# A change to a kernel

A Trainium2 kernel in Tile for eight cores. Each change is traced through the code before it is run; then its result is given, and at the end why.

## The inputs

From the reference program:

~~~python
kernel_name = 'mk_decoder_postln_d1_seqx_r4_c6a8c0'
~~~

The reference program's inputs, by name, type and shape, before any split over the cores:

~~~text
x: bfloat16 [16, 128, 256]
ctx_1024: bfloat16 [16, 128, 256]
L0_attn_w_q: bfloat16 [256, 1024]
L0_attn_w_k: bfloat16 [256, 1024]
L0_attn_w_v: bfloat16 [256, 1024]
L0_attn_w_o: bfloat16 [1024, 256]
L0_xattn_Wq: bfloat16 [256, 1024]
L0_xattn_Wk: bfloat16 [256, 1024]
L0_xattn_Wv: bfloat16 [256, 1024]
L0_xattn_Wo: bfloat16 [1024, 256]
L0_ffn_router_kernel_DE: bfloat16 [256, 8]
L0_ffn_kernel_gating_EDF: bfloat16 [8, 256, 512]
L0_ffn_kernel_up_EDF: bfloat16 [8, 256, 512]
L0_ffn_kernel_down_EFD: bfloat16 [8, 512, 256]
~~~

## The kernel

This version passes the check below.

~~~python
import ml_dtypes
import numpy as np
from concourse import mybir
from concourse.libnrt import get_dma_mask_from_physical, logical_to_physical_core_id, PhysicalAddress
BF = mybir.dt.bfloat16
HF = mybir.dt.float16
F32 = mybir.dt.float32
ALU = mybir.AluOpType
ACTF = mybir.ActivationFunctionType
BIG = 1.0e30
SHARD = ("core_a", "core_b", "hbm")
ORDER = """
tin 0@P0; tinE 0@A; Q 0@P0; K 0 0@P1; QE 0@A; K 0 2@P2; KE 0 0@A; Q 2@P0; KE 0 2@A; V 0 0 0@P1; QE 2@A;
V 0 1 0@P2; VE 0 0 0@A; S 0 0 0@P03; S 0 1 0@P45; VE 0 1 0@A; M 0 0 0 1@D; K 0 6@P1; M 0 1 0 0@D; K 0 4@P2;
KE 0 6@A; V 0 1 1@P3; M 0 1 0 1@D; KE 0 4@A; Q 6@P1; VE 0 1 1@A; M 0 0 0 0@D; Q 4@P5; QE 6@A; MM 0 1 0@D;
tin 1@P0; MM 0 0 0@D; QE 4@A; T 0 1 0@P1; V 0 0 1@P3; tinE 1@D; TE 0 1 0@A; T 0 0 0@P5; S 0 0 1@P02;
VE 0 0 1@A; TE 0 0 0@D; ST 0 0 0@P51; M 0 0 1 1@D; S 0 1 1@P34; X 0 0 0 0@A; M 0 0 1 0@D; ST 0 1 0@P67;
X 0 0 0 1@A; M 0 1 1 1@D; K 1 4@P5; X 0 1 0 0@A; MM 0 0 1@D; AV 0 0 0@P10; KE 1 4@A; M 0 1 1 0@D; T 0 0 1@P6;
K 1 0@P4; TE 0 0 1@A; X 0 1 0 1@A; N 0 0 0@D; ST 0 0 1@P36; KE 1 0@A; AV 0 1 0@P75; X 0 0 1 0@A; MM 0 1 1@D;
V 1 0 0@P0; N 0 1 0@D; X 0 0 1 1@A; T 0 1 1@P3; OT 0 0 0@P1; VE 1 0 0@A; AV 0 0 1@P64; OTE 0 0 0@D;
TE 0 1 1@A; OT 0 1 0@P5; N 0 0 1@D; ST 0 1 1@P30; OTE 0 1 0@A; V 1 0 1@P1; X 0 1 1 1@A; X 0 1 1 0@A;
OT 0 0 1@P4; VE 1 0 1@D; V 1 1 0@P0; OTE 0 0 1@A; AV 0 1 1@P36; VE 1 1 0@A; O 0 0@P4; N 0 1 1@D; OT 0 1 1@P3;
LN 0 0@D; V 1 1 1@P6; OTE 0 1 1@A; K 1 2@P0; PW 0 0@G; VE 1 1 1@A; O 0 1@P3; KE 1 2@A; HI 0 0@D; LO 0 0@A;
X1T 0@P0; K 1 6@P6; LN 0 1@D; X1E 0@A; LOS 0 0@G; XQ 0 4@P0; KE 1 6@A; PW 0 1@G; XQ 0 0@P4; XQE 0 4@A;
HI 0 1@D; XQE 0 0@A; S 1 0 1@P06; X1T 1@P1; LO 0 1@A; M 1 0 1 0@D; S 1 0 0@P45; X1E 1@A; LOS 0 1@G;
M 1 0 0 0@D; XQ 1 0@P1; M 1 0 1 1@D; XQ 1 4@P0; XQE 1 0@A; M 1 0 0 1@D; T 1 0 1@P6; XQE 1 4@A; S 1 1 0@P14;
TE 1 0 1@A; T 1 0 0@P5; M 1 1 0 1@D; S 1 1 1@P03; TE 1 0 0@A; ST 1 0 1@P67; M 1 1 1 0@D; ST 1 0 0@P45;
X 1 0 1 0@A; M 1 1 1 1@D; X 1 0 1 1@A; M 1 1 0 0@D; T 1 1 1@P3; X 1 0 0 0@A; AV 1 0 1@P76; TE 1 1 1@D;
T 1 1 0@P1; X 1 0 0 1@A; ST 1 1 1@P30; N 1 0 1@D; TE 1 1 0@A; AV 1 0 0@P54; X 1 1 1 1@A; ST 1 1 0@P12;
N 1 0 0@D; X 1 1 1 0@A; OT 1 0 1@P0; X 1 1 0 0@A; AV 1 1 1@P36; OTE 1 0 1@D; X 1 1 0 1@A; OT 1 0 0@P4;
N 1 1 1@D; OTE 1 0 0@A; AV 1 1 0@P20; TL@A; O 1 0@P4; N 1 1 0@D; OT 1 1 0@P0; LN 1 0@D; OT 1 1 1@P2;
OTE 1 1 0@A; OTE 1 1 1@D; PW 1 0@G; O 1 1@P2; HI 1 0@D; LO 1 0@A; X2T 0 0@P0; LN 1 1@D; LOS 1 0@G; X2E 0 0@A;
GG 0 6@P0; PW 1 1@G; GU 0 6@P4; SI 0 6@A; HI 1 1@D; GG 0 0@P3; MU 0 6@D; X2T 1 0@P0; LO 1 1@A; GG 0 2@P6;
X2E 1 0@A; LOS 1 1@D; GU 0 2@P4; SI 0 0@A; SI 0 2@A; GG 1 4@P0; GG 1 6@P3; MU 0 2@D; SI 1 4@A; X2T 1 1@P6;
GG 0 4@P2; SI 1 6@A; X2E 1 1@D; GU 0 4@P6; SI 0 4@A; X2T 0 1@P3; R 1@P4; MU 0 4@D; DD 0 6@P2; X2E 0 1@A;
R 0@P3; R1 1@D; GG 1 3@P0; R1 0@D; GG 0 3@P6; R2 1@A; SI 1 3@A; R2b 1@D; GG 0 7@P3; R2 0@A; SI 0 3@A;
GU 0 7@P0; R2b 0@D; R3 1@A; SI 0 7@A; GG 1 5@P6; R3b 1@D; GG 1 0@P3; R3 0@A; SI 1 5@A; GU 1 0@P4; MU 0 7@D;
SI 1 0@A; GU 0 3@P6; R3b 0@D; DD 0 7@P0; MU 0 3@D; GG 0 1@P3; AC 0 7@D; DD 0 3@P6; SI 0 1@A; AC 0 6@D;
GU 0 1@P0; MU 1 0@D; GU 1 3@P3; MU 0 1@D; DD 1 0@P4; MU 1 3@D; GG 1 7@P0; AC 0 3@D; GU 1 7@P3; SI 1 7@A;
AC 1 0@D; DD 1 3@P6; MU 1 7@D; GG 0 5@P0; AC 1 3@D; DD 1 7@P3; SI 0 5@A; GU 0 5@P6; AC 1 7@D; GU 0 0@P0;
MU 0 5@D; GU 1 4@P3; MU 0 0@D; DD 0 5@P6; MU 1 4@D; DD 0 0@P0; AC 0 5@D; DD 1 4@P3; AC 0 0@D; DD 0 4@P6;
AC 1 4@D; DD 0 2@P0; AC 0 4@D; DD 0 1@P3; AC 0 2@D; GU 1 5@P6; AC 0 1@D; GG 1 1@P0; FL 0@D; GG 1 2@P3;
SI 1 1@A; MU 1 5@D; FP 0@G; GU 1 6@P4; SI 1 2@A; DD 1 5@P6; FM 0@D; MU 1 6@D; GU 1 2@P3; AC 1 5@D; GU 1 1@P0;
MU 1 2@D; DD 1 6@P6; MU 1 1@D; DD 1 2@P3; AC 1 6@D; DD 1 1@P0; AC 1 2@D; AC 1 1@D; FL 1@D; FP 1@G; FM 1@D;
"""
def input_shard_spec():
    return {"x": (SHARD, None, None), "ctx_1024": (SHARD, None, None)}
def _consts():
    pos = np.arange(128)
    cls = (pos // 64) * 4 + pos % 4
    ok = (cls[:, None] // 4 == cls[None] // 4) | (cls[:, None] % 4 == cls[None] % 4)
    onehot = (np.arange(8)[:, None] == cls[None]).astype(np.float32)
    dis = np.zeros((8, 128), np.float32)
    for c in range(8):
        rep = np.where(cls == c)[0][0]
        dis[c] = np.where(ok[rep], 0.0, -BIG)
    ident = np.eye(128, dtype=np.float32)
    nm = np.zeros((128, 128), np.float32)
    ma = np.zeros((128, 128), np.float32)
    sel = np.zeros((128, 8, 128), np.float32)
    for base in (0, 64):
        nm[:, base + 16 : base + 24] = dis.T
        ma[base + 16 : base + 24] = dis
        for p in range(8):
            sel[base + p, p] = -1.0
            sel[base + 16 : base + 24, p] = onehot
    head = np.concatenate([ident, nm, ma], axis=1)
    return head.astype(ml_dtypes.bfloat16), sel.reshape(128, 1024).astype(ml_dtypes.bfloat16)
def kernel(tc, ins, outs):
    nc = tc.nc
    out = outs[0]
    head_np, sel_np = _consts()
    head_d = nc.inline_tensor(head_np, name="c_head")
    sel_d = nc.inline_tensor(sel_np, name="c_sel")
    import contextlib
    with contextlib.ExitStack() as st:
        pool = st.enter_context(tc.sbuf_pool(name="main", bufs=1))
        ring = st.enter_context(tc.sbuf_pool(name="ring", bufs=1))
        psF = st.enter_context(tc.psum_pool(name="psF", bufs=1))
        x_sb = pool.tile([128, 2, 256], BF, name="x_sb")
        c_sb = pool.tile([128, 2, 256], BF, name="c_sb")
        head = pool.tile([128, 384], BF, name="head")
        sel = pool.tile([128, 8, 128], BF, name="sel")
        wq = pool.tile([128, 2, 1024], BF, name="wq")
        wk = pool.tile([128, 2, 1024], BF, name="wk")
        wv = pool.tile([128, 2, 1024], BF, name="wv")
        wo = pool.tile([128, 8, 256], BF, name="wo")
        xwq = pool.tile([128, 2, 1024], BF, name="xwq")
        xwk = pool.tile([128, 2, 1024], BF, name="xwk")
        xwv = pool.tile([128, 2, 1024], BF, name="xwv")
        xwo = pool.tile([128, 8, 256], BF, name="xwo")
        wr = pool.tile([128, 2, 8], BF, name="wr")
        wg = [pool.tile([128, 2, 512], BF, name=f"wg{e}") for e in range(8)]
        wu = [pool.tile([128, 2, 512], BF, name=f"wu{e}") for e in range(8)]
        wd = [pool.tile([128, 4, 256], BF, name=f"wd{e}") for e in range(8)]
        def kview(name, h=None):
            a = ins[name]
            a = a[:, :] if h is None else a[:, h * 512 : (h + 1) * 512]
            return a.rearrange("(k p) n -> p k n", p=128)
        nc.sync.dma_start(out=x_sb[:], in_=ins["x"][:, :, :].rearrange("b t d -> t b d"))
        nc.scalar.dma_start(out=head[:], in_=head_d[:])
        for h in range(2):
            s = slice(h * 512, (h + 1) * 512)
            nc.sync.dma_start(out=wq[:, :, s], in_=kview("L0_attn_w_q", h))
            nc.sync.dma_start(out=wk[:, :, s], in_=kview("L0_attn_w_k", h))
            if h == 0:
                nc.sync.dma_start(out=sel[:], in_=sel_d[:].rearrange("p (a b) -> p a b", a=8))
            nc.sync.dma_start(out=wv[:, :, s], in_=kview("L0_attn_w_v", h))
        nc.sync.dma_start(out=c_sb[:], in_=ins["ctx_1024"][:, :, :].rearrange("b t d -> t b d"))
        nc.sync.dma_start(out=wo[:], in_=ins["L0_attn_w_o"][:, :].rearrange("(c p) n -> p c n", p=128))
        nc.sync.dma_start(out=xwk[:], in_=kview("L0_xattn_Wk"))
        nc.sync.dma_start(out=xwq[:], in_=kview("L0_xattn_Wq"))
        nc.sync.dma_start(out=xwv[:], in_=kview("L0_xattn_Wv"))
        nc.sync.dma_start(out=xwo[:], in_=ins["L0_xattn_Wo"][:, :].rearrange("(c p) n -> p c n", p=128))
        nc.sync.dma_start(out=wr[:], in_=ins["L0_ffn_router_kernel_DE"][:, :].rearrange("(k p) n -> p k n", p=128))
        for e in range(8):
            nc.sync.dma_start(out=wg[e][:], in_=ins["L0_ffn_kernel_gating_EDF"][e, :, :].rearrange("(k p) n -> p k n", p=128))
            nc.sync.dma_start(out=wu[e][:], in_=ins["L0_ffn_kernel_up_EDF"][e, :, :].rearrange("(k p) n -> p k n", p=128))
            nc.sync.dma_start(out=wd[e][:], in_=ins["L0_ffn_kernel_down_EFD"][e, :, :].rearrange("(c p) n -> p c n", p=128))
        identb = head[:, 0:128]
        nm0 = head[:, 128:256]
        ma = head[:, 256:384]
        identh = pool.tile([128, 128], HF, name="identh")
        nc.vector.tensor_copy(identh[:], identb)
        half = pool.tile([128, 1], F32, name="half")
        nc.gpsimd.memset(half[:], -0.5)
        nms = {}
        for a in range(2):
            for b in range(2):
                for g in range(2):
                    t = pool.tile([128, 128], BF, name=f"nm{a}{b}{g}")
                    nms[a, b, g] = t
                    if a == 0:
                        nc.gpsimd.tensor_copy(t[:], nm0)
                    else:
                        nc.gpsimd.memset(t[:], 0.0)
        every = pool.tile([128, 2, 7, 256], BF, name="every")
        nc.gpsimd.memset(every[:], 0.0)
        warm = pool.tile([128, 512], BF, name="warm")
        nc.vector.memset(warm[:], 0.0)
        def evac(eng, dst, src):
            if eng == "D":
                nc.vector.tensor_copy(dst, src)
            else:
                nc.scalar.copy(dst, src)
        def two(eng):
            return nc.vector if eng == "D" else nc.gpsimd
        qT = [pool.tile([128, 8, 256], HF, name=f"qT{a}") for a in range(2)]
        kT = [pool.tile([128, 8, 256], HF, name=f"kT{a}") for a in range(2)]
        va = [pool.tile([128, 2, 16, 65], HF, name=f"va{a}") for a in range(2)]
        for a in range(2):
            nc.gpsimd.memset(va[a][:, :, :, 64:65], 1.0)
        srcT = [pool.tile([128, 2, 256], BF, name=f"srcT{a}") for a in range(2)]
        o_sb = {}
        oT = {}
        for a in range(2):
            for b in range(2):
                o_sb[a, b] = pool.tile([128, 8, 2, 64], HF, name=f"osb{a}{b}")
                oT[a, b] = pool.tile([128, 8, 128], HF, name=f"oT{a}{b}")
        x1h = [pool.tile([128, 256], HF, name=f"x1h{b}") for b in range(2)]
        x1l = [pool.tile([128, 256], HF, name=f"x1l{b}") for b in range(2)]
        x1T = [pool.tile([128, 2, 128], HF, name=f"x1T{b}") for b in range(2)]
        x2h = [pool.tile([128, 256], HF, name=f"x2h{b}") for b in range(2)]
        x2l = [pool.tile([128, 256], HF, name=f"x2l{b}") for b in range(2)]
        x2T = [pool.tile([128, 2, 2, 128], HF, name=f"x2T{b}") for b in range(2)]
        w8 = [pool.tile([128, 8], F32, name=f"w8{b}") for b in range(2)]
        mine = [pool.tile([128, 256], BF, name=f"mine{b}") for b in range(2)]
        Wk, Wv, Wo = (wk, xwk), (wv, xwv), (wo, xwo)
        hi = (x1h, x2h)
        lo = (x1l, x2l)
        srcs = (x_sb, c_sb)
        ps = {}
        sb = {}
        count = {}
        spare = {}
        def fresh(shape, dt, kind):
            n = count[kind] = count.get(kind, -1) + 1
            return pool.tile(shape, dt, name=f"{kind}{n}")
        def slot(shape, dt, kind, key):
            if spare.get(kind):
                name = spare[kind].pop(0)
            else:
                n = count[kind] = count.get(kind, -1) + 1
                name = f"{kind}{n}"
            held[key] = (kind, name)
            sb[key] = pool.tile(shape, dt, name=name)
            return sb[key]
        def last(key):
            kind, name = held.pop(key)
            spare.setdefault(kind, []).append(name)
            return sb[key]
        held = {}
        class Ops:
            def tin(self, bk, eng, a):
                p = ps["tin", a] = bk([128, 2, 2, 128], BF)
                for k in range(2):
                    for b in range(2):
                        nc.tensor.transpose(p[:, k, b, :], srcs[a][:, b, k * 128 : (k + 1) * 128], identb)
            def tinE(self, bk, eng, a):
                evac(eng, srcT[a][:], ps["tin", a][:].rearrange("p k b t -> p k (b t)"))
            def proj(self, bk, w, a, c):
                p = bk([128, 2, 256])
                for j in range(2):
                    for k in range(2):
                        nc.tensor.matmul(
                            p[:, j, :], w[:, k, (c + j) * 128 : (c + j + 1) * 128], srcT[a][:, k, :],
                            start=(k == 0), stop=(k == 1),
                        )
                return p
            def Q(self, bk, eng, c):
                ps["q", c] = self.proj(bk, wq, 0, c)
            def QE(self, bk, eng, c):
                evac(eng, qT[0][:, c : c + 2, :], ps["q", c][:])
            def K(self, bk, eng, a, c):
                ps["k", a, c] = self.proj(bk, Wk[a], a, c)
            def KE(self, bk, eng, a, c):
                evac(eng, kT[a][:, c : c + 2, :], ps["k", a, c][:])
            def V(self, bk, eng, a, b, h):
                p = ps["v", a, b, h] = bk([128, 8, 64])
                for k in range(2):
                    nc.tensor.matmul(
                        p[:].rearrange("p a b -> p (a b)"), srcT[a][:, k, b * 128 : (b + 1) * 128],
                        Wv[a][:, k, h * 512 : (h + 1) * 512], start=(k == 0), stop=(k == 1),
                    )
            def VE(self, bk, eng, a, b, h):
                evac(eng, va[a][:, b, h * 8 : (h + 1) * 8, 0:64], ps["v", a, b, h][:])
            def X1T(self, bk, eng, b):
                p = ps["x1", b] = bk([128, 2, 128], HF)
                for k in range(2):
                    nc.tensor.transpose(p[:, k, :], x1h[b][:, k * 128 : (k + 1) * 128], identh[:])
            def X1E(self, bk, eng, b):
                evac(eng, x1T[b][:], ps["x1", b][:])
            def XQ(self, bk, eng, b, c):
                p = ps["xq", b, c] = bk([128, 4, 128])
                for j in range(4):
                    for k in range(2):
                        nc.tensor.matmul(
                            p[:, j, :], xwq[:, k, (c + j) * 128 : (c + j + 1) * 128], x1T[b][:, k, :],
                            start=(k == 0), stop=(k == 1),
                        )
            def XQE(self, bk, eng, b, c):
                evac(eng, qT[1][:, c : c + 4, b * 128 : (b + 1) * 128], ps["xq", b, c][:])
            def S(self, bk, eng, a, b, g):
                ts = slice(b * 128, (b + 1) * 128)
                p = ps["s", a, b, g] = [bk([128, 4, 128]) for _ in range(2)]
                for j in range(4):
                    for par in range(2):
                        r = slice(par * 64, par * 64 + 64)
                        nc.tensor.matmul(
                            p[par][:, j, :], qT[a][r, g * 4 + j, ts], kT[a][r, g * 4 + j, ts],
                            start=True, stop=True,
                        )
            def M(self, bk, eng, a, b, g, par):
                x = ps["s", a, b, g][par]
                if a == 1:
                    nc.vector.tensor_reduce(
                        nms[a, b, g][:, par * 64 + g * 4 : par * 64 + g * 4 + 4], x[:],
                        axis=mybir.AxisListType.X, op=ALU.max,
                    )
                    return
                if par == 0 or ("cm", b, g) not in sb:
                    sb.setdefault(("cm", b, g), fresh([128, 2, 4, 8], F32, "cm"))
                nc.vector.tensor_reduce(
                    sb["cm", b, g][:, par].rearrange("p h (s r) -> p (h s) r", s=2),
                    x[:].rearrange("p h (s j r) -> p (h s) r j", s=2, r=4),
                    axis=mybir.AxisListType.X, op=ALU.max,
                )
            def MM(self, bk, eng, a, b, g):
                cm = sb["cm", b, g][:].rearrange("p a h c -> p (a h) c")
                nc.vector.tensor_tensor(
                    cm, cm, nm0[:, 16:24].rearrange("p (o c) -> p o c", o=1).broadcast_to([128, 8, 8]), op=ALU.add
                )
                nc.vector.tensor_reduce(
                    nms[a, b, g][:].rearrange("p (a x) -> p a x", a=2)[:, :, g * 4 : g * 4 + 4],
                    sb["cm", b, g][:], axis=mybir.AxisListType.X, op=ALU.max,
                )
            def T(self, bk, eng, a, b, g):
                p = ps["t", a, b, g] = bk([128, 128], BF)
                nc.tensor.transpose(p[:], nms[a, b, g][:], identb)
            def TE(self, bk, eng, a, b, g):
                mt = sb["mt", a, b, g] = fresh([128, 128], BF, "mt")
                evac(eng, mt[:], ps["t", a, b, g][:])
            def ST(self, bk, eng, a, b, g):
                ts = slice(b * 128, (b + 1) * 128)
                mt = sb["mt", a, b, g]
                p = ps["st", a, b, g] = [bk([128, 4, 128]) for _ in range(2)]
                for j in range(4):
                    for acc in range(2):
                        for par in range(2):
                            r = slice(par * 64, par * 64 + 64)
                            if acc == 0:
                                nc.tensor.matmul(
                                    p[par][:, j, :], kT[a][r, g * 4 + j, ts], qT[a][r, g * 4 + j, ts],
                                    start=True, stop=False,
                                )
                            else:
                                nc.tensor.matmul(
                                    p[par][:, j, :], sel[r, g * 4 + j, :], mt[r, :], start=False, stop=True,
                                )
            def X(self, bk, eng, a, b, g, par):
                pT = slot([128, 4, 128], HF, "pT", ("p", a, b, g, par))
                nc.scalar.activation(pT[:], ps["st", a, b, g][par][:], ACTF.Exp, scale=0.125)
            def AV(self, bk, eng, a, b, g):
                p1 = bk([128, 65])
                po = bk([128, 7, 65])
                ps["av", a, b, g] = (p1, po)
                for h in (7, 0, 1, 2, 3, 4, 5, 6):
                    nc.tensor.matmul(
                        po[:, h, :] if h < 7 else p1[:], sb["p", a, b, g, h % 2][:, h // 2, :],
                        va[a][:, b, g * 8 + h, :], start=True, stop=True,
                    )
                for par in range(2):
                    last(("p", a, b, g, par))
            def N(self, bk, eng, a, b, g):
                p1, po = ps["av", a, b, g]
                rc = fresh([128, 8, 1], F32, "rc")
                ov = o_sb[a, b][:, g * 4 : g * 4 + 4, :, :].rearrange("p j a c -> p (j a) c")
                nc.vector.reciprocal(rc[:, 7], p1[:, 64:65])
                nc.vector.reciprocal(rc[:, 0:7], po[:, :, 64:65])
                nc.vector.tensor_scalar_mul(ov[:, 7], p1[:, 0:64], rc[:, 7])
                nc.vector.tensor_tensor(
                    ov[:, 0:7], po[:, :, 0:64], rc[:, 0:7].broadcast_to([128, 7, 64]), op=ALU.mult,
                )
            def OT(self, bk, eng, a, b, g):
                p = ps["ot", a, b, g] = bk([128, 4, 128], HF)
                for j in range(4):
                    nc.tensor.transpose(
                        p[:, j, :], o_sb[a, b][:, g * 4 + j, :, :].rearrange("p a c -> p (a c)"), identh[:]
                    )
            def OTE(self, bk, eng, a, b, g):
                evac(eng, oT[a, b][:, g * 4 : g * 4 + 4, :], ps["ot", a, b, g][:])
            def O(self, bk, eng, a, b):
                p = ps["o", a, b] = bk([128, 256])
                if a == 0:
                    nc.tensor.matmul(p[:], identb, x_sb[:, b, :], start=True, stop=False)
                else:
                    nc.tensor.matmul(p[:], identh[:], x1h[b][:], start=True, stop=False)
                    nc.tensor.matmul(p[:], identh[:], x1l[b][:], start=False, stop=False)
                for c in range(8):
                    nc.tensor.matmul(p[:], oT[a, b][:, c, :], Wo[a][:, c, :], start=False, stop=(c == 7))
            def stats(self, key, x):
                bs = fresh([128, 6], F32, "bs")
                nc.vector.bn_stats(bs[:], x)
                mv = sb["mv", key] = fresh([128, 2], F32, "mv")
                nc.vector.bn_aggr(mv[:], bs[:])
                ve = sb["ve", key] = fresh([128, 1], F32, "ve")
                nc.vector.tensor_scalar_add(ve[:], mv[:, 1:2], 1e-5)
            def rstd(self, key):
                rs = sb["rs", key] = fresh([128, 1], F32, "rs")
                nc.gpsimd.tensor_tensor(rs[:], sb["ve", key][:], half[:], op=ALU.pow)
            def LN(self, bk, eng, a, b):
                self.stats((a, b), ps["o", a, b][:])
            def PW(self, bk, eng, a, b):
                self.rstd((a, b))
            def HI(self, bk, eng, a, b):
                mv, rs = sb["mv", (a, b)], sb["rs", (a, b)]
                nc.vector.tensor_scalar(
                    hi[a][b][:], ps["o", a, b][:], mv[:, 0:1], rs[:], op0=ALU.subtract, op1=ALU.mult
                )
                nb = sb["nb", a, b] = fresh([128, 1], F32, "nb")
                nc.vector.scalar_tensor_tensor(nb[:], mv[:, 0:1], -1.0, rs[:], op0=ALU.mult, op1=ALU.mult)
            def LO(self, bk, eng, a, b):
                xf = sb["xf", a, b] = fresh([128, 256], F32, "xf")
                nc.scalar.activation(
                    xf[:], ps["o", a, b][:], ACTF.Identity, scale=sb["rs", (a, b)][:], bias=sb["nb", a, b][:]
                )
            def LOS(self, bk, eng, a, b):
                two(eng).tensor_tensor(lo[a][b][:], sb["xf", a, b][:], hi[a][b][:], op=ALU.subtract)
            def X2T(self, bk, eng, b, i):
                p = ps["x2", b, i] = bk([128, 2, 128], HF)
                src = (x2h, x2l)[i][b]
                for k in range(2):
                    nc.tensor.transpose(p[:, k, :], src[:, k * 128 : (k + 1) * 128], identh[:])
            def X2E(self, bk, eng, b, i):
                evac(eng, x2T[b][:, i], ps["x2", b, i][:])
            def R(self, bk, eng, b):
                pl = ps["r", b] = bk([128, 8])
                n = 0
                for i in range(2):
                    for k in range(2):
                        nc.tensor.matmul(pl[:], x2T[b][:, i, k, :], wr[:, k, :], start=(n == 0), stop=(n == 3))
                        n += 1
            def R1(self, bk, eng, b):
                lg = sb["lg", b] = fresh([128, 8], F32, "lg")
                nc.vector.tensor_copy(lg[:], ps["r", b][:])
                m8 = sb["m8", b] = fresh([128, 8], F32, "m8")
                nc.vector.max(m8[:], lg[:])
                ngm = sb["ngm", b] = fresh([128, 1], F32, "ngm")
                nc.vector.tensor_scalar_mul(ngm[:], m8[:, 0:1], -0.5)
            def R2(self, bk, eng, b):
                th = sb["th", b] = fresh([128, 8], F32, "th")
                nc.scalar.activation(th[:], sb["m8", b][:], ACTF.Tanh, scale=0.5, bias=sb["ngm", b][:])
            def R2b(self, bk, eng, b):
                th = sb["th", b]
                om = fresh([128, 8], F32, "om")
                nc.vector.tensor_scalar(om[:], th[:], -1.0, 1.0, op0=ALU.mult, op1=ALU.add)
                nc.vector.reciprocal(om[:], om[:])
                pr = fresh([128, 8], F32, "pr")
                se = fresh([128, 1], F32, "se")
                nc.vector.scalar_tensor_tensor(pr[:], th[:], 1.0, om[:], op0=ALU.add, op1=ALU.mult, accum_out=se[:])
                nc.vector.reciprocal(se[:], se[:])
                z = sb["z", b] = fresh([128, 1], F32, "z")
                nc.vector.tensor_scalar(z[:], pr[:, 1:2], -1.0, 1.0, op0=ALU.mult, op1=ALU.add)
                nc.vector.tensor_tensor(z[:], z[:], se[:], op=ALU.mult)
            def R3(self, bk, eng, b):
                tw = sb["tw", b] = fresh([128, 1], F32, "tw")
                nc.scalar.activation(tw[:], sb["z", b][:], ACTF.Tanh, scale=0.5)
            def R3b(self, bk, eng, b):
                lg, m8, tw = sb["lg", b], sb["m8", b], sb["tw", b]
                w2 = fresh([128, 1], F32, "w2")
                nc.vector.tensor_scalar(w2[:], tw[:], -0.5, 0.5, op0=ALU.mult, op1=ALU.add)
                wa = fresh([128, 8], F32, "wa")
                wb = fresh([128, 8], F32, "wb")
                nc.vector.tensor_scalar(wa[:], lg[:], m8[:, 0:1], tw[:], op0=ALU.is_ge, op1=ALU.mult)
                nc.vector.tensor_scalar(wb[:], lg[:], m8[:, 1:2], w2[:], op0=ALU.is_ge, op1=ALU.mult)
                nc.vector.tensor_tensor(w8[b][:], wa[:], wb[:], op=ALU.add)
            def up(self, bk, w, x):
                p = bk([128, 4, 128])
                for f in range(4):
                    for k in range(2):
                        nc.tensor.matmul(
                            p[:, f, :], w[:, k, f * 128 : (f + 1) * 128], x[:, k, :], start=(k == 0), stop=(k == 1),
                        )
                return p
            def TL(self, bk, eng):
                nc.scalar.activation(fresh([128, 1], F32, "dummy")[:], half[:], ACTF.Silu)
            def GG(self, bk, eng, b, e):
                ps["g", b, e] = self.up(bk, wg[e], x2T[b][:, 0])
            def SI(self, bk, eng, b, e):
                sg = slot([128, 4, 128], BF, "sg", ("sg", b, e))
                nc.scalar.activation(sg[:], ps["g", b, e][:], ACTF.Silu)
            def GU(self, bk, eng, b, e):
                ps["u", b, e] = self.up(bk, wu[e], x2T[b][:, 0])
            def MU(self, bk, eng, b, e):
                hT = slot([128, 4, 128], BF, "hT", ("h", b, e))
                nc.vector.tensor_tensor(hT[:], last(("sg", b, e))[:], ps["u", b, e][:], op=ALU.mult)
            def DD(self, bk, eng, b, e):
                p = ps["d", b, e] = bk([128, 256])
                hT = last(("h", b, e))
                for c in range(4):
                    nc.tensor.matmul(p[:], hT[:, c, :], wd[e][:, c, :], start=(c == 0), stop=(c == 3))
            def AC(self, bk, eng, b, e):
                prev = sb.get(("acc", b), sb["xf", 1, b])
                acc = sb["acc", b] = fresh([128, 256], F32, "acc") if ("acc", b) not in sb else prev
                nc.vector.scalar_tensor_tensor(
                    acc[:], ps["d", b, e][:], w8[b][:, e : e + 1], prev[:], op0=ALU.mult, op1=ALU.add
                )
            def FL(self, bk, eng, b):
                self.stats(("f", b), sb["acc", b][:])
            def FP(self, bk, eng, b):
                self.rstd(("f", b))
            def FM(self, bk, eng, b):
                mv, rs = sb["mv", ("f", b)], sb["rs", ("f", b)]
                nc.vector.tensor_scalar(
                    mine[b][:], sb["acc", b][:], mv[:, 0:1], rs[:], op0=ALU.subtract, op1=ALU.mult
                )
        E = mybir.EngineType
        with tc.manual_schedule(engines={E.PE, E.Activation, E.DVE, E.Pool}):
            wps = psF.tile([128, 512], F32, name="bank0")
            def heat(n):
                for _ in range(n):
                    nc.tensor.matmul(wps[:], warm[:, 0:128], warm[:], start=True, stop=True)
            heat(5)
            every_op = Ops()
            for item in ORDER.replace("\n", " ").split(";"):
                if not item.strip():
                    continue
                call, where = item.strip().split("@")
                name, *args = call.split()
                banks = list(where[1:])
                def bk(shape, dt=F32, banks=banks):
                    return psF.tile(shape, dt, name=f"bank{banks.pop(0)}")
                getattr(every_op, name)(bk, where[0], *map(int, args))
        with tc.collective(replica_groups=[list(range(8))], shared_outs=[every[:]], sems=2) as cc:
            for arm in tc.SwitchCoreId([mybir.EngineType.Pool]):
                me = int(arm) % 128
                rank = arm.logical % 8
                root = logical_to_physical_core_id(arm.logical - rank, arm.node_id_4)
                if rank:
                    pa = PhysicalAddress.from_phys(root, node_id=arm.node_id_4)
                    for b in range(2):
                        cc.remote_dma(
                            every[:, b, rank - 1, :], mine[b][:], remote_sem=cc.sems[b],
                            pid=pa.pnc, routing_id=pa.rid,
                            dma_engine_mask=get_dma_mask_from_physical(me, root),
                        )
                else:
                    cc.wait_entry_barrier(synchronizes=[every[:]])
                    total = 0
                    for r in range(1, 8):
                        p = logical_to_physical_core_id(arm.logical + r, arm.node_id_4)
                        total += bin(get_dma_mask_from_physical(p, int(arm) % 128)).count("1")
                    for b in range(2):
                        cc.wait_inc(cc.sems[b], total, acquire=[every[:, b]])
        for b in range(2):
            nc.sync.dma_start(out=out[b, :, :], in_=mine[b][:])
        for b in range(2):
            nc.sync.dma_start(
                out=out[:, :, :].rearrange("(r b) t d -> b t r d", b=2)[b, :, 1:8, :], in_=every[:, b],
            )
~~~

## The check

Each version is built for the chip and then run in the instruction-level simulator with its race detector on. The run must end, and the outputs must be finite and agree with the reference within bounds. A version can fail by a data race, a semaphore race, a deadlock, NaN or inf, wrong values, a read of memory that it has not written, or a refusal by the build. The simulator fills memory that was never written with NaN and refuses most reads of bytes that still belong to an earlier tile. Tile gives a tile its slot at its first write; tiles of one tag take their slots in the order in which the code first writes them, while other ready work may be reordered; a deadlock over slots is found when the kernel is built.

## Change 1, to the kernel above

~~~diff
--- before.py
+++ after.py
@@ -456,8 +456,8 @@
                 )
         E = mybir.EngineType
         with tc.manual_schedule(engines={E.PE, E.Activation, E.DVE, E.Pool}):
-            wps = psF.tile([128, 512], F32, name="bank0")
             def heat(n):
+                wps = psF.tile([128, 512], F32, name="bank7")
                 for _ in range(n):
                     nc.tensor.matmul(wps[:], warm[:, 0:128], warm[:], start=True, stop=True)
             heat(5)
@@ -471,6 +471,8 @@
                 def bk(shape, dt=F32, banks=banks):
                     return psF.tile(shape, dt, name=f"bank{banks.pop(0)}")
                 getattr(every_op, name)(bk, where[0], *map(int, args))
+                if item.strip().startswith("tin 0"):
+                    heat(2)
         with tc.collective(replica_groups=[list(range(8))], shared_outs=[every[:]], sems=2) as cc:
             for arm in tc.SwitchCoreId([mybir.EngineType.Pool]):
                 me = int(arm) % 128
~~~

### Trace

1. The diff, hunk by hunk.
 - Hunk 1a removes `wps = psF.tile([128, 512], F32, name="bank0")` from the level of the schedule block.
 - Hunk 1b puts `wps = psF.tile([128, 512], F32, name="bank7")` inside `heat(n)`, so each call makes a new tile under the tag bank7. Shape and dtype are unchanged, at 512 × 4 = 2048 bytes per partition.
 - Hunk 2 adds `heat(2)` after any item whose stripped text starts with "tin 0".

2. How often does the new test fire? The string is split on ";" and each item is stripped. The first item is "tin 0@P0", which matches. The second is "tinE 0@A", whose fourth character is "E", so it does not match. "tin 1@P0" has a 1 after the space. No other item begins with "tin 0". So `heat` runs twice: `heat(5)` before the loop, and `heat(2)` between "tin 0@P0" and "tinE 0@A" in program order.

3. Names and operands. `heat` closes over `psF`, `warm` and `nc`, all defined earlier. `warm` is [128, 512] bf16, zeroed by `nc.vector.memset(warm[:], 0.0)` ahead of the block, so both operands are written before the first read. The stationary slice is 128 columns, the moving operand 512 columns, and the output 512 fp32, exactly one bank. The Trainium skill's PSUM page allows one matmul one bank. Legal.

4. Space. bank7 is already a tag of `psF`: "ST 0 1 0@P67" pops "6" and then "7". Its S and ST tiles are [128, 4, 128] fp32, 2048 bytes, so the slot does not grow. bank0 still holds tiles such as the first one of "S 0 0 0@P03", also 2048 bytes. The set of tags stays bank0 to bank7, eight banks.

5. Can the slot of bank7 jam with one buffer? The first writes come in code order: the `heat(5)` tile, the `heat(2)` tile, then par 1 of "ST 0 1 0". Tile 1 is touched by five matmuls only and nobody reads it, so its release depends on those five alone. Tile 2 begins with the sixth heating matmul, later on the same TensorE queue. No instruction behind it on that queue is needed to free tile 1, so no cycle forms. Tile 2 is touched by two matmuls, and ST 0 1 0 comes far later on the same queue. That wait is also satisfied by work already issued ahead.

6. Is the overwrite of one heating tile by the next ordered? All the writers are TensorE matmuls, and the skill's TensorE page states that matmuls start and complete in program order. The moving operand starts at partition 0 and spans 128 rows, so these are full-array matmuls, not different row tiles. ST 0 1 0 does use the row halves `r`, but its first write to a new bank7 tile follows the release of the old one. That closes the write-after-write question.

7. Does the heating clash with an evacuation? While `heat(2)` writes bank7, ScalarE may run `evac(eng, srcT[a][:], ...)` on bank0. These are different banks, so the collision rule is not touched. Any earlier reader of bank7 would matter, but none exists: banks named before ST 0 1 0 are 0 to 5, the last of them in "ST 0 0 0@P51".

8. Did anything rely on bank0 having been filled with zeros? "tin 0" now makes the first write there. Its loops over k = 0, 1 and b = 0, 1 transpose four 128-column blocks, covering all of [128, 2, 2, 128]. `tinE` reads precisely that. The next tile, Q 0, writes j = 0 and j = 1, with k = 0 carrying `start=True`, so all 512 columns are fresh and stale written-bits do not matter.

9. Do the heating bits in bank7 disturb ST 0 1 0? For j = 0 the acc = 0 matmul has `start=True`, which overwrites its 128 columns and clears the bank's bits; acc = 1 then accumulates onto those same columns. Then j = 1 starts anew, clearing bits of the finished j = 0 columns but not their data; j = 3 ends likewise. X reads only after all four. The zeros left by heating never enter a sum.

10. Neighbours of the added matmuls: before them the four transposes of tin 0, after them Q 0, which still needs the `srcT` written by tinE and the freed bank0. Neither dependency names bank7. The collective, its semaphores and the final DMAs are not altered.

11. Weighing: no fault was met. The riskiest new access is the second bank7 tile in `heat(2)`, written over a tile of the same tag. It is closed by `nc.tensor.matmul(wps[:], ...)` being the only accessor of both, on one in-order engine. The forecast is a pass with unchanged values.

Verdict before the run: it passes the check (chance of passing: 96 in 100).

### Result

The version passed the check.

## Why change 1 passed

A near version deadlocked:

~~~text
concourse.bass_interp.DeadlockException: Deadlock detected!
Tile bank0_246 (needed by I-247, InstMatmult from kernel.py::198) is waiting for a slot of tag 'bank0' (without tag= or offset=, a tile's tag is its name) of pool 'psF' (bufs=1); all of that tag's slots are held by bank0_240.
If the tiles on a line above must be live at the same time, raise bufs= for their tag or give some of them another tag.
Core 0, ins I-248, InstMatmult from kernel.py::198 deadlocked waiting for instruction I-247, InstMatmult from kernel.py::198 to start in instruction I-248
[cut]
~~~

From that version to this one:

~~~diff
--- before.py
+++ after.py
@@ -457,6 +457,6 @@
         E = mybir.EngineType
         with tc.manual_schedule(engines={E.PE, E.Activation, E.DVE, E.Pool}):
-            wps = psF.tile([128, 512], F32, name="bank0")
             def heat(n):
+                wps = psF.tile([128, 512], F32, name="bank7")
                 for _ in range(n):
                     nc.tensor.matmul(wps[:], warm[:, 0:128], warm[:], start=True, stop=True)
~~~

The change could most easily have broken at the heating tile's slot, because `heat` now runs on both sides of `tin 0`. Tags in `psF` have one buffer, and a tile keeps its slot until its last accessor is done. Here `wps = psF.tile([128, 512], F32, name="bank7")` stands inside `heat`, so the five-matmul tile and the two-matmul tile are separate. Each is released by matmuls that stand ahead of the next tile of bank7: the `heat(2)` tile for the first, a tile of `ST 0 1 0@P67` for the second.

The near version differs only in that line: one `wps` named bank0, made outside `heat`. Its message says bank0_246 waits for the slot held by bank0_240. The names and the differing lines make bank0_240 the shared `wps` and bank0_246 the tile of `tin 0@P0`, I-247 being likely its first transpose. The two added matmuls still used `wps` but stood behind that transpose on TensorE's queue, so the holder could not end.

The rule comes from the message: a new tile cannot start while all of its tag's slots are held. A fresh tile per call, or bank7 alone, would each likely break the cycle; neither alone was run.

On a chip. No chip run of this version is shown, and a pass in the simulator leaves that open.

The trace in hindsight. The forecast was right. Step 5 decided it: each heating tile is freed by matmuls issued ahead of the next bank7 tile. Steps 7 and 8 add that bank0 is free for `tin 0` and that nothing needed its zeros.

One detail in step 7 is false: "the last of them in "ST 0 0 0@P51"". The last TensorE item before `ST 0 1 0@P67` is `S 0 1 1@P34`; the banks named before it are still 0 to 5, so the conclusion stands. Step 4 also errs in "Its S and ST tiles": no S item names bank 7. The ST tiles there already take 2048 bytes, so the slot still does not grow.

The result settles the slot doubt of step 5, which is a matter of the build, and, for the simulator only, the value doubts of steps 8 and 9. The trace did not ask what one `wps` tile on bank0 spanning `tin 0` would do, which is the near version's fault.

To carry over. When a warm-up write is repeated later in the order on a tag with one buffer, check whether its tile is made anew for each call, and whether another tile of that tag is first written between the calls on the same engine.
